# A change to a kernel

A Trainium2 kernel in Tile for eight cores. Each change is traced through the code before it is run; then its result is given, and at the end why.

## The inputs

From the reference program:

~~~python
kernel_name = 'mk_seq_postln_d1_jaxref_r8_39c0b5'
~~~

The reference program's inputs, by name, type and shape, before any split over the cores:

~~~text
L0_attn_x: bfloat16 [1, 2048, 128]
L0_attn_W_dq: bfloat16 [64, 128]
L0_attn_W_uq: bfloat16 [128, 64]
L0_attn_W_dkv: bfloat16 [64, 128]
L0_attn_W_uk: bfloat16 [128, 64]
L0_attn_W_uv: bfloat16 [128, 64]
L0_attn_W_o: bfloat16 [128, 128]
L0_ffn_w_router: bfloat16 [128, 8]
L0_ffn_wi: bfloat16 [8, 128, 512]
L0_ffn_wo: bfloat16 [8, 512, 128]
~~~

## The kernel

This version passes the check below.

~~~python
from contextlib import ExitStack
from concourse import mybir
import concourse.bass as bass
F32 = mybir.dt.float32
BF = mybir.dt.bfloat16
F16 = mybir.dt.float16
I32 = mybir.dt.int32
U32 = mybir.dt.uint32
ALU = mybir.AluOpType
AF = mybir.ActivationFunctionType
AX = mybir.AxisListType
ET = mybir.EngineType
RG = [list(range(8))]
SCALE = 8.0 ** -0.5
EPS = 1e-5
CAP = 80.0
HEAD = 155.0
TOP = 212.0
SAFE = 1e-30
def input_shard_spec():
    return {"L0_attn_W_o": (("core_a", "core_b", "hbm"), None)}
def exchange(tc, o, i, **k):
    with tc.collective(replica_groups=RG, shared_outs=[o], sems=1) as cc:
        (r,) = cc.sems
        inc = cc.remote_dma_broadcast_einops(o, i, remote_sem=r, **k)
        cc.wait_inc(r, inc, acquire=[o])
def kernel(tc, ins, outs):
    nc = tc.nc
    with tc.sbuf_pool(name="const", bufs=1) as cp, tc.sbuf_pool(name="work", bufs=1) as wp, \
            tc.psum_pool(name="ps", bufs=1) as ps:
        with ExitStack() as order:
            body(tc, nc, ins, outs[0], cp, wp, ps, order)
def body(tc, nc, ins, out, cp, wp, ps, order):
    order.enter_context(tc.manual_schedule(engines={ET.PE, ET.Activation, ET.DVE}))
    x = ins["L0_attn_x"]
    V_, A_, T_, G_ = nc.vector, nc.scalar, nc.tensor, nc.gpsimd
    def sb(shape, dt, name):
        return cp.tile(shape, dt, name=name)
    def tmp(shape, dt, name, bufs=2):
        return wp.tile(shape, dt, name=name, tag=name, bufs=bufs)
    cnt = [2]
    ring, rest = [0, 1, 2], [7]
    mcnt = [0]
    def bank(i):
        return ps.tile([128, 512], F32, name=f"bank{i}", tag=f"bank{i}", bufs=1, offset=2048 * i)
    def pair():
        i = ring[cnt[0] % len(ring)]
        cnt[0] += 1
        return i
    def stile():
        i = pair()
        return ps.tile([128, 2, 512], F32, name=f"pair{i}", tag=f"pair{i}", bufs=1, offset=4096 * i)
    def stwo():
        i = pair()
        return bank(2 * i), bank(2 * i + 1)
    def mtile():
        mcnt[0] += 1
        return bank(rest[mcnt[0] % len(rest)])
    iop = sb([128, 1], I32, "iop")
    ioc = sb([128, 128], F32, "ioc")
    wuq = sb([128, 64], BF, "wuq")
    wuk = sb([128, 64], BF, "wuk")
    wuv = sb([128, 64], BF, "wuv")
    wdq = sb([64, 128], BF, "wdq")
    wdkv = sb([64, 128], BF, "wdkv")
    wo_s = sb([16, 128], BF, "wo_s")
    xt = sb([128, 2, 8, 128], BF, "xt")
    warm = sb([128, 128], BF, "warm")
    A_.preload_act_table_set("natural_log_exp_and_others")
    nc.sync.dma_start(out=wuq[:], in_=ins["L0_attn_W_uq"][:, :])
    nc.sync.dma_start(out=wuk[:], in_=ins["L0_attn_W_uk"][:, :])
    nc.sync.dma_start(out=wdq[:], in_=ins["L0_attn_W_dq"][:, :])
    nc.sync.dma_start(out=wdkv[:], in_=ins["L0_attn_W_dkv"][:, :])
    for hf in range(2):
        nc.sync.dma_start(out=xt[:, hf], in_=x[0, 1024 * hf:1024 * hf + 1024, :].rearrange("(p j) c -> p j c", j=8))
    V_.memset(warm[:], 0.5)
    G_.iota(iop[:], [[0, 1]], base=0, channel_multiplier=1)
    G_.iota(ioc[:], [[1, 128]], base=0, channel_multiplier=0, allow_small_or_imprecise_dtypes=True)
    G_.dma_start(out=wo_s[:], in_=ins["L0_attn_W_o"][:, :])
    G_.dma_start(out=wuv[:], in_=ins["L0_attn_W_uv"][:, :])
    pid_v = V_.partition_id()
    pid_g = G_.partition_id()
    pid_s = nc.sync.partition_id()
    iopf = sb([128, 1], F32, "iopf")
    V_.tensor_copy(iopf[:], iop[:])
    idf = sb([128, 128], F32, "idf")
    V_.tensor_scalar(idf[:], ioc[:], iopf[:, 0:1], None, ALU.is_equal)
    idb = sb([128, 128], BF, "idb")
    V_.tensor_copy(idb[:], idf[:])
    PH = sb([128, 4, 32], F16, "PH")
    PL = sb([128, 4, 32], F16, "PL")
    G_.memset(PH[:], 0.0)
    G_.memset(PL[:], 0.0)
    wdqs = sb([64, 16], F32, "wdqs")
    G_.tensor_copy(wdqs[:], wdq[:, bass.ds(pid_g * 16, 16)])
    wdkv32 = sb([64, 128], F32, "wdkv32")
    G_.tensor_copy(wdkv32[:], wdkv[:])
    CP = sb([128, 4, 4, 128], F16, "CP")
    G_.memset(CP[:, 1], 0.0)
    V = sb([128, 16, 2, 9], F32, "V")
    G_.memset(V[:, :, :, 8:9], 1.0)
    qmi = sb([128, 1], I32, "qmi")
    V_.tensor_single_scalar(qmi[:], iop[:], 31, ALU.bitwise_and)
    qm = sb([128, 1], F32, "qm")
    V_.tensor_copy(qm[:], qmi[:])
    row0 = sb([128, 1], F32, "row0")
    t0 = sb([128, 1], F32, "t0")
    t1 = sb([128, 1], F32, "t1")
    mnk = sb([128, 1], F32, "mnk")
    mnq = sb([128, 1], F32, "mnq")
    idh = sb([128, 128], F16, "idh")
    hkm = sb([128, 2, 128], F16, "hkm")
    hm = sb([128, 2], F32, "hm")
    hbi = sb([128, 1], I32, "hbi")
    hb = sb([128, 1], F32, "hb")
    WSC = bank(6)
    def keep_warm(n, cols=512, dst=None):
        for _ in range(n):
            T_.matmul((WSC if dst is None else dst)[:, 0:cols], warm[:],
                      warm[:].unsqueeze(1).to_broadcast([128, cols // 128, 128]), start=True, stop=True)
    keep_warm(5)
    keep_warm(1, 128)
    m = mtile()
    T_.matmul(m[0:64, 0:128], wuq[:], idb[:], start=True, stop=True)
    T_.matmul(m[0:64, 128:192], wuq[:], wuk[:], start=True, stop=True)
    keep_warm(2)
    U = sb([64, 64], F32, "U")
    V_.tensor_copy(U[:], m[0:64, 128:192])
    uqs = sb([64, 16], BF, "uqs")
    V_.tensor_copy(uqs[:], m[0:64, bass.ds(pid_v * 16, 16)])
    V_.tensor_single_scalar(row0[:], qm[:], 0.0, ALU.is_equal)
    V_.tensor_single_scalar(t0[:], qm[:], 9.0, ALU.is_ge)
    V_.tensor_single_scalar(t1[:], qm[:], 17.0, ALU.is_ge)
    V_.tensor_single_scalar(hbi[:], iop[:], 5, ALU.logical_shift_right)
    V_.tensor_single_scalar(mnq[:], t1[:], -1.0, ALU.mult)
    V_.tensor_sub(mnk[:], t1[:], t0[:])
    V_.tensor_copy(hb[:], hbi[:])
    w = mtile()
    T_.matmul(w[0:64, 64:80], U[:], wdqs[:], start=True, stop=True)
    T_.matmul(w[:, 0:16], wdq[:], uqs[:], start=True, stop=True)
    keep_warm(1)
    kv = sb([64, 16], F32, "kv")
    V_.tensor_copy(kv[:], w[0:64, 64:80])
    V_.tensor_add(mnk[:], mnk[:], row0[:])
    for h in range(2):
        V_.tensor_single_scalar(hm[:, h:h + 1], hb[:], float(h), ALU.is_equal)
    V_.tensor_copy(idh[:], idf[:])
    T_.matmul(w[:, 16:32], wdkv32[:], kv[:], start=True, stop=True)
    w4 = w[:, 0:32].rearrange("p (g d) -> p g d", g=4).unsqueeze(2).to_broadcast([128, 4, 3, 8])
    PH4 = PH[:, :, 1:25].rearrange("p g (a d) -> p g a d", a=3)
    PL4 = PL[:, :, 1:25].rearrange("p g (a d) -> p g a d", a=3)
    V_.tensor_copy(PH4, w4)
    V_.tensor_tensor(PL4, w4, PH4, ALU.subtract)
    xT = sb([128, 2048], BF, "xT")
    def transpose_x(g, dst):
        hf, lo = g // 2, 64 * (g % 2)
        sv = dst.rearrange("c (p j) -> c j p", j=8)
        for j in range(8):
            T_.matmul(sv[:, j, :], xt[lo:lo + 64, hf, j, :], idb[lo:lo + 64, lo:lo + 64], start=True, stop=True)
    QA = sb([128, 2048], F16, "QA")
    KA = sb([128, 2048], F16, "KA")
    WT = {0: PH, 1: PL}
    def project(dst, qk, G):
        cols = slice(512 * G, 512 * G + 512)
        for n in range(2):
            for par in range(2):
                T_.matmul(dst[64 * par:64 * par + 64, :],
                          WT[n][:, 2 * qk:2 * qk + 2, :].rearrange("p h c -> p (h c)"), xT[:, cols],
                          start=n == 0, stop=n == 1)
    kxs = []
    def norm_a(blocks, nv):
        for n_, blk in enumerate(blocks):
            T_.matmul(nv[:, 32 * n_:32 * n_ + 32], xT[:, 128 * blk:128 * blk + 128], PH[:, :, 1:9],
                      start=True, stop=True)
    def norm_b(sq, nb):
        n2 = sb([128, 4, nb], F32, f"n2{len(kxs)}")
        V_.reduce_sum(n2[:].rearrange("p g b -> p b g"), sq[:].rearrange("p (b g d) -> p b g d", b=nb, g=4), axis=AX.X)
        return n2
    def norm_c(n2, nb, nv):
        T_.matmul(nv[0:2 * nb, 384:512], n2[:, 2:4, :].rearrange("p h b -> p (h b)"), idf[:], start=True, stop=True)
        km = tmp([24, 1], F32, "km")
        V_.reduce_max(km[0:2 * nb], nv[0:2 * nb, 384:512], axis=AX.X)
        return km
    def norm_d(km, nb, nv):
        T_.matmul(nv[:, 0:2 * nb], km[0:2 * nb, 0:1].to_broadcast([2 * nb, 128]), idf[0:2 * nb, 0:2 * nb],
                  start=True, stop=True)
        kx = sb([128, 2], F32, f"kx{len(kxs)}")
        V_.reduce_max(kx[:], nv[:, 0:2 * nb].rearrange("p (h b) -> p h b", h=2), axis=AX.X)
        if kxs:
            V_.tensor_tensor(kx[:], kx[:], kxs[-1][:], ALU.max)
        kxs.append(kx)
    def norm_e(n2, nb):
        b9 = tmp([128, 12, 2], F32, "b9")
        V_.scalar_tensor_tensor(b9[:, 0:nb], n2[:, 0:2, :].rearrange("p h b -> p b h"), 9.05,
                                kxs[-1][:].unsqueeze(1).to_broadcast([128, nb, 2]), ALU.mult, ALU.mult)
        bi = tmp([128, 12, 2], I32, "bi")
        V_.tensor_single_scalar(bi[:, 0:nb], b9[:, 0:nb].bitcast(I32), 1, ALU.logical_shift_right)
        bs = sb([128, nb, 2], I32, f"bs{len(kxs)}")
        V_.tensor_single_scalar(bs[:], bi[:, 0:nb], 0x1FC00000, ALU.add)
        return bs
    def sample(G, hq, dst):
        for i in range(1 if G == 0 else 0, 4):
            T_.matmul(dst[:, 128 * i:128 * i + 128], hq[:, 128 * i:128 * i + 128], hkm[:, :, 0:64],
                      start=True, stop=True)
    def sample0(hq, dst):
        T_.matmul(dst[:, 0:256], hq[:, 0:128], hkm[:].rearrange("p h k -> p (h k)"), start=True, stop=True)
        for h in range(2):
            T_.matmul(dst[:, 128 * h:128 * h + 128], idb[:], negm[:], start=False, stop=True, skip_group_check=True)
    def ref_max(cm, dst, i0):
        V_.reduce_max(cm[:, i0:4].rearrange("p i h -> p (i h)"),
                      dst[:, 128 * i0:512].rearrange("p (i h k) -> p (i h) k", i=4 - i0, h=2), axis=AX.X)
    def ref_place(G, cm, bs, b0):
        i0 = 1 if G == 0 else 0
        cr = tmp([128, 4, 2], F32, "cr")
        V_.scalar_tensor_tensor(cr[:, i0:4], bs[:].bitcast(F32)[:, b0 + i0:b0 + 4, :], -3 * (TOP + HEAD), cm[:, i0:4],
                                ALU.add, ALU.max)
        if i0:
            V_.tensor_copy(cr[:, 0, :], cm[:, 0, :])
        V_.tensor_scalar(CP[:, G].rearrange("p i (a h z) -> p i a h z", a=2, h=2)[:, :, :, :, 0],
                         cr[:].unsqueeze(2).to_broadcast([128, 4, 2, 2]), -1.0 / 3, -HEAD, ALU.mult, ALU.add)
    def place_ref(G, dst):
        for i in range(4):
            T_.matmul(dst[:, 128 * i:128 * i + 128], CP[:, G, i, :], idh[:], start=False, stop=True,
                      skip_group_check=True)
    def low(dst, hi, mn, src):
        V_.scalar_tensor_tensor(dst, hi, mn[:, 0:1], src, ALU.mult, ALU.add)
    def hik(dst, src, act):
        if act:
            A_.activation(dst, src, AF.Identity, bias=row0[:, 0:1])
        else:
            V_.tensor_scalar(dst, src, row0[:, 0:1], None, ALU.add)
    def hiq(dst, src, act):
        if act:
            A_.activation(dst, src, AF.Copy)
        else:
            V_.tensor_copy(dst, src)
    def qc(G):
        return slice(512 * G, 512 * G + 512)
    WVh = sb([128, 16], F16, "WVh")
    WVl = sb([128, 16], F16, "WVl")
    woT = sb([128, 16], BF, "woT")
    kvv = sb([64, 16], F32, "kvv")
    def value_weights_a(m):
        T_.matmul(m[:, 0:16], wo_s[:], idb[0:16, 0:16], start=True, stop=True)
        A_.activation(woT[:], m[:, 0:16], AF.Copy)
    def value_weights_b(m):
        T_.matmul(m[0:64, 16:32], wuv[:], woT[:], start=True, stop=True)
        A_.activation(kvv[:], m[0:64, 16:32], AF.Copy)
    def value_weights_c(m):
        T_.matmul(m[:, 32:48], wdkv32[:], kvv[:], start=True, stop=True)
        A_.activation(WVh[:], m[:, 32:48], AF.Copy)
        V_.tensor_tensor(WVl[:], m[:, 32:48], WVh[:], ALU.subtract)
    negm = sb([128, 128], BF, "negm")
    negT = sb([128, 128], BF, "negT")
    hk0 = sb([128, 512], F16, "hk0")
    hk1 = sb([128, 512], F16, "hk1")
    hq0 = sb([128, 512], F16, "hq0")
    hq1 = sb([128, 512], F16, "hq1")
    bk0, bq1, bx0, bx1, bx2, bx3 = bank(0), bank(1), bank(2), bank(3), bank(4), bank(5)
    nv = WSC
    transpose_x(0, bx0[:])
    A_.activation(xT[:, 0:512], bx0[:], AF.Copy)
    transpose_x(1, bx1[:])
    V_.tensor_copy(xT[:, 512:1024], bx1[:])
    bw = mtile()
    value_weights_a(bw)
    project(bk0[:], 1, 0)
    for h in range(2):
        A_.activation(hkm[:, h, :], bk0[:, 0:128], AF.Copy, scale=hm[:, h:h + 1])
    value_weights_b(bw)
    project(bq1[:], 0, 1)
    hiq(hq1[:], bq1[:], False)
    norm_a(range(8), nv)
    sq = sb([128, 256], F32, "sq8a")
    A_.activation(sq[:], nv[:, 0:256], AF.Square)
    n2 = norm_b(sq, 8)
    value_weights_c(bw)
    hik(hk0[:], bk0[:], True)
    ms = bank(3)
    sample(1, hq1, ms[:])
    km = norm_c(n2, 8, nv)
    cm1 = tmp([128, 4, 2], F32, "cm")
    ref_max(cm1, ms, 0)
    bk1 = bank(2)
    project(bk1[:], 1, 1)
    norm_d(km, 8, nv)
    keep_warm(2, dst=bw)
    bs = norm_e(n2, 8)
    ref_place(1, cm1, bs, 4)
    bq0 = WSC
    project(bq0[:], 0, 0)
    hiq(hq0[:], bq0[:], True)
    transpose_x(2, bx2[:])
    transpose_x(3, bx3[:])
    A_.activation(xT[:, 1024:1536], bx2[:], AF.Copy)
    A_.activation(xT[:, 1536:2048], bx3[:], AF.Copy)
    low(KA[:, qc(0)], hk0[:], mnk, bk0[:])
    hik(hk1[:], bk1[:], True)
    place_ref(1, bq1[:])
    keep_warm(4, dst=bw)
    low(QA[:, qc(1)], hq1[:], mnq, bq1[:])
    order.close()
    order.enter_context(tc.manual_schedule(engines={ET.PE, ET.Activation}))
    sel = sb([128, 18], F32, "sel")
    mT = sb([128, 128], F32, "mT")
    W15 = sb([128, 15, 128], BF, "W15")
    Wp = sb([128, 8, 128], BF, "Wp")
    onesb = sb([128, 128], BF, "onesb")
    epst = sb([128, 1], F32, "epst")
    wr = sb([128, 8], BF, "wr")
    wr32 = sb([128, 8], F32, "wr32")
    wrc = sb([128, 8], F32, "wrc")
    cen = sb([128, 128], F32, "cen")
    xo = sb([128, 2, 128], BF, "xo")
    wi = sb([128, 8, 512], BF, "wi")
    wo = sb([128, 8, 4, 128], BF, "wo")
    nc.sync.dma_start(out=xo[:], in_=x[0, :, :].rearrange("(T p r) c -> p T r c", T=2, r=8)[:, :, bass.ds(pid_s, 1), :])
    nc.sync.dma_start(out=wr[:], in_=ins["L0_ffn_w_router"][:, :])
    for hh in range(2):
        nc.sync.dma_start(out=wi[:, 4 * hh:4 * hh + 4, :],
                          in_=ins["L0_ffn_wi"][4 * hh:4 * hh + 4].rearrange("e h f -> h e f"))
        nc.sync.dma_start(out=wo[:, 4 * hh:4 * hh + 4, :, :],
                          in_=ins["L0_ffn_wo"][4 * hh:4 * hh + 4].rearrange("e (p f) h -> p e f h", f=4))
    G_.memset(CP[:, 0], 0.0)
    G_.tensor_scalar(negm[:], ioc[:], iopf[:, 0:1], -1e30, ALU.is_gt, ALU.mult)
    G_.tensor_scalar(negT[:], ioc[:], iopf[:, 0:1], -1e30, ALU.is_lt, ALU.mult)
    G_.tensor_scalar(mT[:], ioc[:], iopf[:, 0:1], None, ALU.is_ge)
    G_.memset(CP[:, 2:4], 0.0)
    G_.memset(epst[:], EPS)
    strict = sb([128, 128], BF, "strict")
    G_.tensor_scalar(strict[:], ioc[:], iopf[:, 0:1], None, ALU.is_gt)
    G_.tensor_copy(W15[:, 0:8, :], strict[:].unsqueeze(1).to_broadcast([128, 8, 128]))
    incl = sb([128, 128], BF, "incl")
    G_.tensor_copy(incl[:], mT[:])
    G_.tensor_copy(W15[:, 8:15, :], incl[:].unsqueeze(1).to_broadcast([128, 7, 128]))
    G_.tensor_copy(Wp[:].rearrange("p s q -> p (s q)"),
                   W15[:].rearrange("p s q -> p (s q)")[:, bass.ds(pid_g * 128, 1024)])
    G_.memset(onesb[:], 1.0)
    G_.tensor_copy(wr32[:], wr[:])
    G_.tensor_single_scalar(cen[:], idf[:], 1.0 / 128, ALU.subtract)
    tgt = sb([128, 1], F32, "tgt")
    def consts():
        V_.tensor_scalar(hbi[:], iop[:], 5, 1, ALU.logical_shift_right, ALU.bitwise_and)
        V_.tensor_copy(hb[:], hbi[:])
        V_.scalar_tensor_tensor(tgt[:], hb[:], 9.0, qm[:], ALU.mult, ALU.add)
        V_.scalar_tensor_tensor(tgt[:], t0[:], -100.0, tgt[:], ALU.mult, ALU.add)
        V_.tensor_scalar(sel[:], ioc[:, 0:18], tgt[:, 0:1], None, ALU.is_equal)
    def router_const():
        m = mtile()
        T_.matmul(m[:, 0:8], cen[:], wr32[:], start=True, stop=True)
        V_.tensor_copy(wrc[:], m[:, 0:8])
    def values(b0, nb, m=None):
        m = mtile() if m is None else m
        for n_ in range(nb):
            blk = b0 + n_
            for n, W_ in enumerate((WVh, WVl)):
                T_.matmul(m[:, 16 * n_:16 * n_ + 16], xT[:, 128 * blk:128 * blk + 128], W_[:], start=n == 0, stop=n == 1)
        V_.tensor_copy(V[:, b0:b0 + nb, :, 0:8], m[:, 0:16 * nb].rearrange("p (b h d) -> p b h d", b=nb, h=2))
    st = {}
    def late_q(G):
        m = mtile()
        project(m[:], 0, G)
        q32 = tmp([128, 512], F32, "q32")
        V_.tensor_copy(q32[:], m[:])
        hq_ = tmp([128, 512], F16, "hql")
        G_.tensor_copy(hq_[:], q32[:])
        G_.tensor_tensor(QA[:, qc(G)], hq_[:], mnq[:, 0:1].to_broadcast([128, 512]), ALU.mult)
        qp = sb([128, 512], F16, f"qp{G}")
        G_.tensor_tensor(qp[:], QA[:, qc(G)], q32[:], ALU.add)
        st["hq%d" % G], st["qp%d" % G] = hq_, qp
    def late_place(G):
        m = mtile()
        for i in range(4):
            T_.matmul(m[:, 128 * i:128 * i + 128], CP[:, G, i, :], idh[:], start=True, stop=True)
        V_.tensor_tensor(QA[:, qc(G)], m[:], st["qp%d" % G][:], ALU.add)
    def late_k(G):
        m = mtile()
        hk_ = tmp([128, 512], F16, "hkl", 1)
        project(m[:], 1, G)
        hik(hk_[:], m[:], False)
        low(KA[:, qc(G)], hk_[:], mnk, m[:])
    def late_sample_a(G):
        cm = tmp([128, 4, 2], F32, "cm")
        m = mtile()
        sample(G, st["hq%d" % G], m[:])
        ref_max(cm, m, 0)
        st["cm"] = cm
    def late_sample_b(G, b0):
        ref_place(G, st["cm"], st["bs8"], b0)
    def late_sample(G, b0):
        late_sample_a(G)
        late_sample_b(G, b0)
    def group0_a():
        cm = tmp([128, 4, 2], F32, "cm")
        m, m0 = mtile(), bank(3)
        sample(0, hq0, m[:])
        sample0(hq0, m0)
        ref_max(cm, m, 1)
        V_.reduce_max(cm[:, 0, :], m0[:, 0:256].rearrange("p (h k) -> p h k", h=2), axis=AX.X)
        ref_place(0, cm, bs, 0)
        low(KA[:, qc(1)], hk1[:], mnk, bk1[:])
    def group0_b():
        place_ref(0, bq0[:])
        low(QA[:, qc(0)], hq0[:], mnq, bq0[:])
    def norm8_a():
        m = mtile()
        norm_a(range(8, 16), m[:])
        nqk = tmp([128, 256], F32, "nqk")
        V_.tensor_copy(nqk[:], m[:, 0:256])
        sq = sb([128, 256], F32, "sq8b")
        V_.tensor_tensor(sq[:], nqk[:], nqk[:], ALU.mult)
        st["sq8"] = sq
    def norm8_c():
        st["n8"] = norm_b(st["sq8"], 8)
        st["km"] = norm_c(st["n8"], 8, mtile())
    def norm8_d():
        norm_d(st["km"], 8, mtile())
        st["bs8"] = norm_e(st["n8"], 8)
    st["yt"] = WSC
    def units(G):
        full = [[[(j, 0, 512, 0)], [(j + 1, 0, 512, 0)]] for j in range(0, 4 * G, 2)]
        return full + [[[(4 * G, 0, 512, 0)], [(4 * G + 1, 128, 384, 0)]],
                       [[(4 * G + 2, 256, 256, 0), (4 * G + 3, 384, 128, 256)]]]
    def scores(G, unit, exact=False):
        ts = [stile() for _ in unit]
        for t, tile_ in zip(ts, unit):
            for (j, off, wdt, col) in tile_:
                for h in range(2):
                    r = 32 * (2 * (j % 2) * (len(tile_) == 1) + h)
                    T_.matmul(t[:, h, col:col + wdt], KA[r:r + 32, 128 * j:128 * j + 128],
                              QA[r:r + 32, 512 * G + off:512 * G + off + wdt], start=True, stop=True)
                if (j == 0 and G == 0) or (exact and j >= 4 * G):
                    for h in range(2):
                        T_.matmul(t[:, h, col:col + 128], idb[:], negT[:], start=False, stop=True, skip_group_check=True)
        Ps = []
        for t, tile_ in zip(ts, unit):
            wtot = sum(c[2] for c in tile_)
            P = tmp([128, 2, 512], F32, "P", 9)
            A_.activation(P[:, :, 0:wtot], t[:, :, 0:wtot], AF.Exp, scale=SCALE)
            Ps.append(P)
        return Ps
    def mask(G, unit, Ps):
        for P, tile_ in zip(Ps, unit):
            for (j, off, wdt, col) in tile_:
                if j >= 4 * G and j > 0:
                    G_.tensor_tensor(P[:, :, col:col + 128], P[:, :, col:col + 128],
                                     mT[:].unsqueeze(1).to_broadcast([128, 2, 128]), ALU.mult)
    def pv(G, unit, Ps):
        yt = st["yt"]
        for P, tile_ in zip(Ps, unit):
            for (j, off, wdt, col) in tile_:
                for h in range(2):
                    r = 32 * (2 * (j % 2) + h)
                    T_.matmul(yt[r:r + 9, off:off + wdt], V[:, j, h, :], P[:, h, col:col + wdt],
                              start=j < 2, stop=j >= 4 * G + 2)
    Y = sb([128, 2, 8, 16], F32, "Y")
    def finish_a(G, last):
        yt = st["yt"]
        if last:
            ysb = [tmp([128, 256], F32, "ysb%d" % a)[:] for a in range(2)]
            V_.tensor_copy(ysb[0], yt[:, 0:256])
            A_.activation(ysb[1], yt[:, 256:512], AF.Copy)
        else:
            y_ = tmp([128, 512], F32, "ysb")
            V_.tensor_copy(y_[:], yt[:])
            ysb = [y_[:, 256 * a:256 * a + 256] for a in range(2)]
        if G == 1:
            V_.memset(yt[64:128, 0:128], 0.0)
        st["ysb"] = ysb
    okc = sb([128, 2], F32, "okc")
    def finish_b(G, exact=False):
        b = G % 2
        ysb = st["ysb"]
        m = mtile()
        mv = m[:, 0:144].rearrange("p (s c) -> p s c", s=8)
        for a in range(2):
            yv = ysb[a].rearrange("p (t s) -> p s t", s=8)
            for S in range(8):
                p0 = 64 * b + 32 * a
                T_.matmul(mv[p0:p0 + 32, S, :], yv[:, S, :], sel[:], start=True, stop=True)
        rng = slice(64 * b, 64 * b + 64)
        mvh = mv[rng].rearrange("p s (h c) -> p s h c", h=2)
        rec = tmp([128, 8, 2], F32, "rec")
        V_.reciprocal(rec[rng], mvh[:, :, :, 8])
        yn = tmp([128, 8, 16], F32, "yn")
        V_.tensor_tensor(yn[rng].rearrange("p s (h d) -> p s h d", h=2), mvh[:, :, :, 0:8],
                         rec[rng].unsqueeze(3).to_broadcast([64, 8, 2, 8]), ALU.mult)
        exchange(tc, Y[rng, G // 2], yn[rng], rearrange="R p S c -> S p R c")
        if not exact:
            ok = tmp([128, 8, 2], F32, "ok")
            V_.tensor_single_scalar(ok[rng], mvh[:, :, :, 8], SAFE, ALU.is_ge)
            V_.tensor_reduce(okc[rng, G // 2:G // 2 + 1], ok[rng].rearrange("p s h -> p (s h)"), axis=AX.X, op=ALU.min)
    def ln_apply(dst, z, mv, r):
        V_.tensor_scalar(dst, z, mv[:, 0:1], r[:, 0:1], ALU.subtract, ALU.mult)
    x1 = sb([128, 2, 128], F32, "x1")
    OUT = sb([128, 2, 128], BF, "OUT")
    ALLO = sb([128, 2, 8, 128], BF, "ALLO")
    mo = [dict(), dict()]
    def moe_z(T):
        z = tmp([128, 128], F32, "z")
        zs = tmp([128, 1], F32, "zs")
        V_.scalar_tensor_tensor(z[:], Y[:, T].rearrange("p r c -> p (r c)"), 1.0, xo[:, T, :], ALU.mult, ALU.add,
                                accum_out=zs[:])
        m = bank(0) if T else mtile()
        T_.matmul(m[:, 0:128], z[:], idf[:], start=True, stop=True)
        mo[T].update(z=z, zm=m, zs=zs)
    def moe_zc(T):
        z, zs = mo[T]["z"], mo[T]["zs"]
        nm = tmp([128, 1], F32, "nm")
        V_.tensor_single_scalar(nm[:], zs[:], -1.0 / 128, ALU.mult)
        zc = tmp([128, 128], F32, "zc")
        V_.tensor_scalar(zc[:], z[:], nm[:, 0:1], None, ALU.add)
        zT = tmp([128, 128], F32, "zT")
        V_.tensor_copy(zT[:], mo[T]["zm"][:, 0:128])
        m = bank(2) if T else mtile()
        T_.matmul(m[:, 0:128], zc[:], idf[:], start=True, stop=True)
        xTb = tmp([128, 128], BF, "xTb")
        if T == 1:
            A_.activation(xTb[:], m[:, 0:128], AF.Copy)
        else:
            V_.tensor_copy(xTb[:], m[:, 0:128])
        mo[T].update(zc=zc, zT=zT, xTb=xTb)
    def moe_logits(T, split=False):
        m = mtile()
        T_.matmul(m[:, 0:8], mo[T]["zT"][:], wrc[:], start=True, stop=True)
        lg = m
        mx = tmp([128, 8], F32, "mx")
        ix = tmp([128, 8], U32, "ix")
        V_.max_with_indices(mx[:], ix[:], lg[:, 0:8])
        mk18 = tmp([128, 2, 9], BF, "mk")
        mk = mk18[:, :, 0:8]
        V_.tensor_tensor(mk18[:, :, 8], okc[:, 0:1].to_broadcast([128, 2]), okc[:, T:T + 1].to_broadcast([128, 2]),
                         ALU.mult)
        V_.tensor_tensor(mk, ioc[:, 0:8].unsqueeze(1).to_broadcast([128, 2, 8]),
                         ix[:, 0:2].unsqueeze(2).to_broadcast([128, 2, 8]), ALU.is_equal)
        MA = tmp([128, 8, 18], BF, "MA")
        exchange(tc, MA[:], mk18[:].rearrange("p k e -> p (k e)"), repeat="R p c -> S p R c")
        mo[T].update(MA=MA, mk=mk, mx=mx)
        if not split:
            moe_ln(T)
    def moe_ln(T):
        moe_ln_a(T)
        moe_ln_b(T)
        moe_ln_c(T)
    def moe_ln_a(T):
        s6 = tmp([128, 6], F32, "ln1s")
        V_.bn_stats(s6[:], mo[T]["zc"][:])
        mv = tmp([128, 2], F32, "ln1m")
        V_.bn_aggr(mv[:], s6[:])
        mo[T]["lnm"] = mv
    def moe_ln_b(T):
        lnv = tmp([128, 1], F32, "ln1l")
        A_.activation(lnv[:], mo[T]["lnm"][:, 1:2], AF.Ln, bias=epst[:, 0:1])
        r = tmp([128, 1], F32, "ln1r")
        A_.activation(r[:], lnv[:], AF.Exp, scale=-0.5)
        mo[T]["lnr"] = r
    def moe_ln_c(T):
        ln_apply(x1[:, T, :], mo[T]["zc"][:], mo[T]["lnm"], mo[T]["lnr"])
    def moe_gates(T, split=False):
        mx, mk, r = mo[T]["mx"], mo[T]["mk"], mo[T]["lnr"]
        nmx = tmp([128, 1], F32, "nmx")
        V_.tensor_scalar(nmx[:], mx[:, 0:1], r[:, 0:1], -1.0, ALU.mult, ALU.mult)
        ex = tmp([128, 8], F32, "ex")
        sm = tmp([128, 1], F32, "sm")
        A_.activation(ex[:], mx[:], AF.Exp, bias=nmx[:, 0:1], scale=r[:, 0:1], accum_out=sm[:])
        mo[T].update(ex=ex, sm=sm)
        if not split:
            moe_gates_b(T)
    def moe_gates_b(T):
        ex, sm, mk, r = mo[T]["ex"], mo[T]["sm"], mo[T]["mk"], mo[T]["lnr"]
        rs = tmp([128, 1], F32, "rs")
        V_.reciprocal(rs[:], sm[:])
        gt = tmp([128, 2], F32, "gt")
        V_.tensor_scalar(gt[:], ex[:, 0:2], rs[:, 0:1], r[:, 0:1], ALU.mult, ALU.mult)
        gm = tmp([128, 2, 8], F32, "gm")
        V_.tensor_tensor(gm[:], mk, gt[:].unsqueeze(2).to_broadcast([128, 2, 8]), ALU.mult)
        mo[T]["gm"] = gm
    bad = sb([1, 1], I32, "bad")
    def moe_pos(T):
        MA, gm = mo[T]["MA"], mo[T]["gm"]
        pos = mtile()
        for k in range(8):
            T_.matmul(pos[:, 0:17], Wp[:, k, :], MA[:, 7 - k, 0:17], start=k == 0, stop=k == 7)
        for k in range(8):
            T_.matmul(pos[:, 9:18], onesb[:], MA[:, k, 0:9], start=False, stop=True, skip_group_check=True)
        cb2 = tmp([128, 16], F32, "cb2")
        V_.scalar_tensor_tensor(cb2[:].rearrange("p (k e) -> p k e", k=2),
                                pos[:, 0:18].rearrange("p (k e) -> p k e", k=2)[:, :, 0:8], CAP, gm[:],
                                ALU.is_lt, ALU.mult)
        cb = tmp([128, 8], F32, "cb")
        V_.tensor_add(cb[:], cb2[:, 0:8], cb2[:, 8:16])
        mo[T]["cb"] = cb
        if T == 1:
            V_.tensor_scalar(bad[:], pos[0:1, 17:18], -1.0, 1024.0, ALU.mult, ALU.add)
    def ffn_in(T, e, hp, act):
        for f in range(4):
            if T == 1:
                T_.matmul(hp[:, 128 * f:128 * f + 128], wi[:, e, f::4], mo[T]["xTb"][:], start=True, stop=True)
                continue
            for q in range(4):
                T_.matmul(hp[32 * q:32 * q + 32, 128 * f:128 * f + 128], wi[:, e, 128 * q + f:128 * q + 128:4],
                          mo[T]["xTb"][:], start=True, stop=True)
        hT = tmp([128, 512], BF, "hT%d" % T, 6)
        if act:
            A_.activation(hT[:], hp, AF.Relu)
        else:
            V_.tensor_relu(hT[:], hp)
        mo[T]["h%d" % e] = hT
    def ffn_out(T, e, o):
        hT = mo[T]["h%d" % e]
        for f in range(4):
            if T == 1:
                T_.matmul(o, hT[:, 128 * f:128 * f + 128], wo[:, e, f, :], start=f == 0, stop=f == 3)
                continue
            for q in range(4):
                T_.matmul(o[32 * q:32 * q + 32], hT[:, 128 * f + 32 * q:128 * f + 32 * q + 32], wo[:, e, f, :],
                          start=f == 0, stop=f == 3)
    def combine(T, e, o):
        if e == 0:
            mo[T]["acc"] = tmp([128, 128], F32, "acc")
        acc = mo[T]["acc"]
        V_.scalar_tensor_tensor(acc[:], o, mo[T]["cb"][:, e:e + 1], x1[:, T, :] if e == 0 else acc[:], ALU.mult, ALU.add)
    def moe_end(T):
        moe_end_a(T)
        moe_end_b(T)
    def moe_end_a(T):
        acc = mo[T]["acc"]
        s6 = tmp([128, 6], F32, "ln2s")
        V_.bn_stats(s6[:], acc[:])
        mv = tmp([128, 2], F32, "ln2m")
        V_.bn_aggr(mv[:], s6[:])
        ac = tmp([128, 128], F32, "ac")
        V_.tensor_scalar(ac[:], acc[:], mv[:, 0:1], None, ALU.subtract)
        mo[T].update(ac=ac, mv2=mv)
    def moe_end_b(T):
        lnv = tmp([128, 1], F32, "ln2l")
        A_.activation(lnv[:], mo[T]["mv2"][:, 1:2], AF.Ln, bias=epst[:, 0:1])
        r = tmp([128, 1], F32, "ln2r")
        A_.activation(r[:], lnv[:], AF.Exp, scale=-0.5)
        A_.activation(OUT[:, T, :], mo[T]["ac"][:], AF.Copy, scale=r[:, 0:1])
        exchange(tc, ALLO[:, T], OUT[:, T, :], repeat="R p c -> S p R c")
        nc.sync.dma_start(out=out[0, 1024 * T:1024 * T + 1024, :].rearrange("(p r) c -> p (r c)", r=8),
                          in_=ALLO[:, T].rearrange("p r c -> p (r c)"))
    def ffn0_in(e, act=False):
        m = mtile()
        ffn_in(0, e, m[:], act)
    def ffn0_out(*es, split=False):
        m = mtile()
        for n_, e in enumerate(es):
            ffn_out(0, e, m[:, 128 * n_:128 * n_ + 128])
        def comb():
            for n_, e in enumerate(es):
                combine(0, e, m[:, 128 * n_:128 * n_ + 128])
        if not split:
            comb()
        return comb
    def ffn_all(T, between=lambda: None):
        O = (bank(4), bank(5), WSC)
        def o1(e):
            b, n_ = ((0, e), (1, e - 3), (2, e - 5))[(e >= 3) + (e >= 5)]
            return O[b][:, 128 * n_:128 * n_ + 128]
        moe_logits(T, True)
        ffn_in(T, 0, bank(3)[:], True)
        ffn_in(T, 1, bank(0)[:], True)
        moe_gates(T, True)
        moe_ln_c(T)
        ffn_in(T, 2, bank(2)[:], True)
        ffn_in(T, 3, bank(1)[:], False)
        moe_gates_b(T)
        ffn_out(T, 0, o1(0))
        ffn_out(T, 1, o1(1))
        ffn_in(T, 4, bank(3)[:], True)
        ffn_in(T, 5, bank(0)[:], False)
        ffn_out(T, 2, o1(2))
        ffn_in(T, 6, bank(2)[:], True)
        between()
        ffn_in(T, 7, bank(1)[:], False)
        ffn_out(T, 3, o1(3))
        moe_pos(T)
        for e in range(4, 8):
            ffn_out(T, e, o1(e))
        cb = mo[T]["cb"]
        tt = tmp([128, 3, 128], F32, "tt", 1)
        for e in range(3):
            A_.activation(tt[:, e, :], o1(e), AF.Copy, scale=cb[:, e:e + 1])
        G_.tensor_tensor(tt[:, 1, :], tt[:, 1, :], tt[:, 2, :], ALU.add)
        acc = tmp([128, 128], F32, "acc1")
        acc2 = tmp([128, 128], F32, "acc2")
        for e in range(3, 8):
            a = (acc2, acc)[e % 2]
            V_.scalar_tensor_tensor(a[:], o1(e), cb[:, e:e + 1],
                                    x1[:, T, :] if e == 3 else tt[:, 0, :] if e == 4 else a[:], ALU.mult, ALU.add)
        V_.tensor_tensor(acc2[:], acc2[:], tt[:, 1, :], ALU.add)
        V_.tensor_tensor(acc[:], acc[:], acc2[:], ALU.add)
        mo[T]["acc"] = acc
    def L(f, *a):
        return lambda: f(*a)
    steps = [(G, u) for G in (1, 0, 2, 3) for u in units(G)]
    def warm0(n):
        return lambda: keep_warm(n, dst=WSC)
    fills = {
        0: ([group0_a], [L(values, 0, 8)]),
        1: ([group0_b], [L(late_q, 2)]),
        2: ([], [norm8_a]),
        3: ([consts], [norm8_c]),
        4: ([norm8_d, L(late_sample_a, 2)], [L(late_sample_b, 2, 0)]),
        5: ([L(late_place, 2)], []),
        6: ([], [L(late_q, 3)]),
        7: ([L(finish_b, 1)], [router_const, L(late_k, 2)]),
        8: ([L(finish_b, 0)], [L(values, 8, 8)]),
        9: ([], [L(moe_z, 0), L(late_sample, 3, 4)]),
        10: ([], [L(moe_zc, 0), L(late_place, 3)]),
        11: ([], [L(moe_logits, 0), L(ffn0_in, 0)]),
        12: ([], [L(moe_gates, 0), L(ffn0_in, 1), L(ffn0_in, 2)]),
        13: ([], [L(moe_pos, 0), L(ffn0_out, 0, 1), L(late_k, 3)]),
        14: ([L(finish_b, 2)], [L(ffn0_in, 3)]),
        15: ([], [L(ffn0_out, 2, 3), L(ffn0_in, 4)]),
        16: ([], [L(ffn0_in, 5)]),
    }
    N = len(steps)
    K2 = 4
    Pq = {}
    nxt = 0
    for k in range(N + 2):
        if k == K2:
            ring[:], rest[:] = [0, 1], [7, 4, 5]
        if k < N:
            Pq[k] = scores(*steps[k], exact=k >= N - 2)
        if 0 < k <= N - 2:
            p = k - 1
            mask(*steps[p], Pq[p])
        for f in fills.get(k, ([], []))[0]:
            f()
        while nxt < N and nxt + (3 if k <= 6 else 2) <= k:
            G, u = steps[nxt]
            pv(G, u, Pq.pop(nxt))
            nxt += 1
            if nxt == N or steps[nxt][0] != G:
                finish_a(G, nxt == N)
        for f in fills.get(k, ([], []))[1]:
            f()
    rest[:] = [7, 4, 5]
    order.close()
    order.enter_context(tc.manual_schedule(engines={ET.PE, ET.Activation, ET.DVE}))
    finish_b(3)
    ffn0_in(6, True)
    ffn0_in(7, True)
    c45 = ffn0_out(4, 5, split=True)
    c67 = ffn0_out(6, 7, split=True)
    keep_warm(2)
    c45()
    rest[:] = [7]
    moe_z(1)
    keep_warm(1, 256)
    moe_zc(1)
    moe_ln_a(1)
    moe_ln_b(1)
    c67()
    keep_warm(1, 256)
    ffn_all(1, L(moe_end, 0))
    moe_end(1)
    order.close()
    order.enter_context(tc.manual_schedule(engines={ET.PE, ET.Activation}))
    flag = nc.values_load(bad[0:1, 0:1], min_val=0, max_val=1024)
    with tc.If(flag > 0):
        cm = sb([128, 4, 2, 5], F32, "cmx")
        for G in range(4):
            V_.memset(cm[:], -1e30)
            for i in range(4):
                q0 = 512 * G + 128 * i
                for n_, k0 in enumerate(range(0, q0 + 128, 512)):
                    wd = min(512, q0 + 128 - k0)
                    for h in range(2):
                        t = bank(h)
                        T_.matmul(t[:, 0:wd], QA[32 * h:32 * h + 32, q0:q0 + 128], KA[32 * h:32 * h + 32, k0:k0 + wd],
                                  start=True, stop=True)
                        if k0 + wd == q0 + 128:
                            T_.matmul(t[:, wd - 128:wd], idb[:], negm[:], start=False, stop=True,
                                      skip_group_check=True)
                        V_.reduce_max(cm[:, i, h, n_:n_ + 1], t[:, 0:wd], axis=AX.X)
            cr = tmp([128, 4, 2], F32, "cr")
            V_.reduce_max(cr[:], cm[:], axis=AX.X)
            V_.tensor_scalar(CP[:, G].rearrange("p i (a h z) -> p i a h z", a=2, h=2)[:, :, :, :, 0],
                             cr[:].unsqueeze(2).to_broadcast([128, 4, 2, 2]), -1.0, None, ALU.mult)
            m = mtile()
            for i in range(4):
                T_.matmul(m[:, 128 * i:128 * i + 128], CP[:, G, i, :], idh[:], start=True, stop=True)
            V_.tensor_tensor(QA[:, qc(G)], m[:], QA[:, qc(G)], ALU.add)
        for G in (1, 0, 2, 3):
            for unit in units(G):
                pv(G, unit, scores(G, unit, True))
            finish_a(G, False)
            finish_b(G, True)
        for T in range(2):
            moe_z(T)
            moe_zc(T)
            moe_ln_a(T)
            moe_ln_b(T)
            ffn_all(T)
            moe_end(T)
~~~

## The check

Each version is built for the chip and then run in the instruction-level simulator with its race detector on. The run must end, and the outputs must be finite and agree with the reference within bounds. A version can fail by a data race, a semaphore race, a deadlock, NaN or inf, wrong values, a read of memory that it has not written, or a refusal by the build. The simulator fills memory that was never written with NaN and refuses most reads of bytes that still belong to an earlier tile. Tile gives a tile its slot at its first write; tiles of one tag take their slots in the order in which the code first writes them, while other ready work may be reordered; a deadlock over slots is found when the kernel is built.

## Change 1, to the kernel above

~~~diff
--- before.py
+++ after.py
@@ -158,14 +158,15 @@
         for j in range(8):
             T_.matmul(sv[:, j, :], xt[lo:lo + 64, hf, j, :], idb[lo:lo + 64, lo:lo + 64], start=True, stop=True)
     QA = sb([128, 2048], F16, "QA")
-    KA = sb([128, 2048], F16, "KA")
+    KA = sb([128, 1024], F16, "KA")
     WT = {0: PH, 1: PL}
     def project(dst, qk, G):
         cols = slice(512 * G, 512 * G + 512)
         for n in range(2):
             for par in range(2):
-                T_.matmul(dst[64 * par:64 * par + 64, :],
-                          WT[n][:, 2 * qk:2 * qk + 2, :].rearrange("p h c -> p (h c)"), xT[:, cols],
+                T_.matmul(dst[64 * par:64 * par + 64, 0:256] if qk else dst[64 * par:64 * par + 64, :],
+                          WT[n][:, 2 * qk:2 * qk + 2, :].rearrange("p h c -> p (h c)"),
+                          xT[:, cols].rearrange("p (a t c) -> p t a c", t=2, c=128)[:, par] if qk else xT[:, cols],
                           start=n == 0, stop=n == 1)
     kxs = []
     def norm_a(blocks, nv):
@@ -252,8 +253,8 @@
         V_.tensor_tensor(WVl[:], m[:, 32:48], WVh[:], ALU.subtract)
     negm = sb([128, 128], BF, "negm")
     negT = sb([128, 128], BF, "negT")
-    hk0 = sb([128, 512], F16, "hk0")
-    hk1 = sb([128, 512], F16, "hk1")
+    hk0 = sb([128, 256], F16, "hk0")
+    hk1 = sb([128, 256], F16, "hk1")
     hq0 = sb([128, 512], F16, "hq0")
     hq1 = sb([128, 512], F16, "hq1")
     bk0, bq1, bx0, bx1, bx2, bx3 = bank(0), bank(1), bank(2), bank(3), bank(4), bank(5)
@@ -275,7 +276,7 @@
     A_.activation(sq[:], nv[:, 0:256], AF.Square)
     n2 = norm_b(sq, 8)
     value_weights_c(bw)
-    hik(hk0[:], bk0[:], True)
+    hik(hk0[:], bk0[:, 0:256], True)
     ms = bank(3)
     sample(1, hq1, ms[:])
     km = norm_c(n2, 8, nv)
@@ -294,8 +295,8 @@
     transpose_x(3, bx3[:])
     A_.activation(xT[:, 1024:1536], bx2[:], AF.Copy)
     A_.activation(xT[:, 1536:2048], bx3[:], AF.Copy)
-    low(KA[:, qc(0)], hk0[:], mnk, bk0[:])
-    hik(hk1[:], bk1[:], True)
+    low(KA[:, 0:256], hk0[:], mnk, bk0[:, 0:256])
+    hik(hk1[:], bk1[:, 0:256], True)
     place_ref(1, bq1[:])
     keep_warm(4, dst=bw)
     low(QA[:, qc(1)], hq1[:], mnq, bq1[:])
@@ -375,10 +376,10 @@
         V_.tensor_tensor(QA[:, qc(G)], m[:], st["qp%d" % G][:], ALU.add)
     def late_k(G):
         m = mtile()
-        hk_ = tmp([128, 512], F16, "hkl", 1)
+        hk_ = tmp([128, 256], F16, "hkl", 1)
         project(m[:], 1, G)
-        hik(hk_[:], m[:], False)
-        low(KA[:, qc(G)], hk_[:], mnk, m[:])
+        hik(hk_[:], m[:, 0:256], False)
+        low(KA[:, 256 * G:256 * G + 256], hk_[:], mnk, m[:, 0:256])
     def late_sample_a(G):
         cm = tmp([128, 4, 2], F32, "cm")
         m = mtile()
@@ -398,7 +399,7 @@
         ref_max(cm, m, 1)
         V_.reduce_max(cm[:, 0, :], m0[:, 0:256].rearrange("p (h k) -> p h k", h=2), axis=AX.X)
         ref_place(0, cm, bs, 0)
-        low(KA[:, qc(1)], hk1[:], mnk, bk1[:])
+        low(KA[:, 256:512], hk1[:], mnk, bk1[:, 0:256])
     def group0_b():
         place_ref(0, bq0[:])
         low(QA[:, qc(0)], hq0[:], mnq, bq0[:])
@@ -426,8 +427,8 @@
         for t, tile_ in zip(ts, unit):
             for (j, off, wdt, col) in tile_:
                 for h in range(2):
-                    r = 32 * (2 * (j % 2) * (len(tile_) == 1) + h)
-                    T_.matmul(t[:, h, col:col + wdt], KA[r:r + 32, 128 * j:128 * j + 128],
+                    r = 32 * (2 * (j % 2) + h)
+                    T_.matmul(t[:, h, col:col + wdt], KA[r:r + 32, 128 * (j // 2):128 * (j // 2) + 128],
                               QA[r:r + 32, 512 * G + off:512 * G + off + wdt], start=True, stop=True)
                 if (j == 0 and G == 0) or (exact and j >= 4 * G):
                     for h in range(2):
@@ -443,8 +444,9 @@
         for P, tile_ in zip(Ps, unit):
             for (j, off, wdt, col) in tile_:
                 if j >= 4 * G and j > 0:
-                    G_.tensor_tensor(P[:, :, col:col + 128], P[:, :, col:col + 128],
-                                     mT[:].unsqueeze(1).to_broadcast([128, 2, 128]), ALU.mult)
+                    (V_ if G == 3 and j >= 14 else G_).tensor_tensor(
+                        P[:, :, col:col + 128], P[:, :, col:col + 128], mT[:].unsqueeze(1).to_broadcast([128, 2, 128]),
+                        ALU.mult)
     def pv(G, unit, Ps):
         yt = st["yt"]
         for P, tile_ in zip(Ps, unit):
@@ -456,14 +458,12 @@
     Y = sb([128, 2, 8, 16], F32, "Y")
     def finish_a(G, last):
         yt = st["yt"]
+        y_ = tmp([128, 512], F32, "ysb")
         if last:
-            ysb = [tmp([128, 256], F32, "ysb%d" % a)[:] for a in range(2)]
-            V_.tensor_copy(ysb[0], yt[:, 0:256])
-            A_.activation(ysb[1], yt[:, 256:512], AF.Copy)
+            A_.activation(y_[:], yt[:], AF.Copy)
         else:
-            y_ = tmp([128, 512], F32, "ysb")
             V_.tensor_copy(y_[:], yt[:])
-            ysb = [y_[:, 256 * a:256 * a + 256] for a in range(2)]
+        ysb = [y_[:, 256 * a:256 * a + 256] for a in range(2)]
         if G == 1:
             V_.memset(yt[64:128, 0:128], 0.0)
         st["ysb"] = ysb
@@ -725,8 +725,8 @@
         if k == K2:
             ring[:], rest[:] = [0, 1], [7, 4, 5]
         if k < N:
-            Pq[k] = scores(*steps[k], exact=k >= N - 2)
-        if 0 < k <= N - 2:
+            Pq[k] = scores(*steps[k])
+        if 0 < k <= N:
             p = k - 1
             mask(*steps[p], Pq[p])
         for f in fills.get(k, ([], []))[0]:
@@ -763,21 +763,25 @@
     order.enter_context(tc.manual_schedule(engines={ET.PE, ET.Activation}))
     flag = nc.values_load(bad[0:1, 0:1], min_val=0, max_val=1024)
     with tc.If(flag > 0):
-        cm = sb([128, 4, 2, 5], F32, "cmx")
+        cm = sb([128, 4, 2, 10], F32, "cmx")
         for G in range(4):
             V_.memset(cm[:], -1e30)
             for i in range(4):
                 q0 = 512 * G + 128 * i
-                for n_, k0 in enumerate(range(0, q0 + 128, 512)):
-                    wd = min(512, q0 + 128 - k0)
-                    for h in range(2):
-                        t = bank(h)
-                        T_.matmul(t[:, 0:wd], QA[32 * h:32 * h + 32, q0:q0 + 128], KA[32 * h:32 * h + 32, k0:k0 + wd],
-                                  start=True, stop=True)
-                        if k0 + wd == q0 + 128:
-                            T_.matmul(t[:, wd - 128:wd], idb[:], negm[:], start=False, stop=True,
-                                      skip_group_check=True)
-                        V_.reduce_max(cm[:, i, h, n_:n_ + 1], t[:, 0:wd], axis=AX.X)
+                nb = q0 // 128 + 1
+                for par in range(2):
+                    np_ = (nb + 1 - par) // 2
+                    for n_, b0 in enumerate(range(0, np_, 4)):
+                        wd = 128 * min(4, np_ - b0)
+                        for h in range(2):
+                            t = bank(h)
+                            r = 64 * par + 32 * h
+                            T_.matmul(t[:, 0:wd], QA[r:r + 32, q0:q0 + 128], KA[r:r + 32, 128 * b0:128 * b0 + wd],
+                                      start=True, stop=True)
+                            if (nb - 1) % 2 == par and 128 * b0 + wd == 128 * np_:
+                                T_.matmul(t[:, wd - 128:wd], idb[:], negm[:], start=False, stop=True,
+                                          skip_group_check=True)
+                            V_.reduce_max(cm[:, i, h, 5 * par + n_:5 * par + n_ + 1], t[:, 0:wd], axis=AX.X)
             cr = tmp([128, 4, 2], F32, "cr")
             V_.reduce_max(cr[:], cm[:], axis=AX.X)
             V_.tensor_scalar(CP[:, G].rearrange("p i (a h z) -> p i a h z", a=2, h=2)[:, :, :, :, 0],
~~~

### Trace

1. The diff, hunk by hunk.
 - `KA` goes from 2048 to 1024 columns. `project` with `qk=1` writes 256 columns per half, parity `par` of the blocks to partitions `64*par..`.
 - `hk0`, `hk1` and `hkl` shrink to 256 columns, and the `hik` and `low` slices follow.
 - `scores` uses `r = 32 * (2 * (j % 2) + h)` for every tile and column `128 * (j // 2)`; its tiles are the `pair` banks.
 - `mask` uses VectorE when `G == 3 and j >= 14`.
 - `finish_a` uses one `ysb` tile, evacuated by ScalarE when last.
 - The main loop drops `exact` and masks up to `k = N`.
 - The fallback under `tc.If` loops over parities; `cmx` has 10 slots.

2. `project`. `xT[:, cols]` has 512 columns; `"p (a t c) -> p t a c"` gives a=2, t=2, c=128, and `[:, par]` gives [128, 2, 128], 256 moving columns against an output of [64, 256]. `keep_warm` already pairs a three-dimensional moving operand with a flat output. For G=0, par=0 holds blocks 0 and 2, par=1 blocks 1 and 3. Each half is opened by `start=n == 0` and continued by n=1. The two halves are different column tiles on the same 128 rows, so their bits lie in different quadrants. Columns 256:512 stay unwritten, and every reader now stays within `0:256`. The step finds nothing.

3. Does `hkm` still hold block 0? It reads `bk0[:, 0:128]`: rows 0-63 are block 0, rows 64-127 now block 1. `hm` was computed with `hb = iop >> 5`, which is 2 or 3 on rows 64-127, so the scale there is 0 for both heads. Finite values times 0 give 0, so the sample is as before. `consts` rewrites `hb`, not `hm`.

4. `KA` indices. Block j = 4G+2a+par lies at column 256G+128a = 128*(j//2), partitions 64*par+32h. Block 0: column 0, rows 0/32. Block 7: j//2=3, column 384, rows 64/96, written by `low(KA[:, 256:512], ...)` in `group0_a` at k=0 and needed at k=3. Block 15: column 896, inside `late_k(3)`'s 768:1024, written at k=13. With N = 4+2+6+8 = 20, that block is scored at k=19. `QA` holds every head in both halves because the query branch of `project` still writes both. All bytes are written before their read.

5. `scores`, row positions. In `units`, the last unit of each G is a single tile `[(4 * G + 2, 256, 256, 0), (4 * G + 3, 384, 128, 256)]`. Other tiles hold one block. The old expression multiplied by `(len(tile_) == 1)`, so both blocks of the double tile started at rows 0/32.
 Trip k=3 (G=1, j=6 and 7), with `t` one `stile()` whose two banks are `t[:, 0]` and `t[:, 1]`:
 - j=6, h=0: r=0, first bank, columns 0:256.
 - j=6, h=1: r=32, second bank, columns 0:256.
 - j=7, h=0: r=64, first bank, columns 256:384.
 - j=7, h=1: r=96, second bank, columns 256:384.
 Can the first and third be in flight together? Their K is 32 and their row groups differ. The Trainium skill's TensorE page says matmuls in distinct row groups run concurrently, starting about 4 ns apart, while a 256-column matmul streams far longer than that. The output covers all 128 partitions, so both write the same bank and quadrants.

6. What orders the third after the first? Both are TensorE instructions on one tile, so only queue order stands between them; the ScalarE `Exp` comes after all four. The PSUM page says different row tiles may not access one bank at the same time, that software must synchronise them, and that two such writes into one bank × quadrant raise a collision or give wrong sums. Disjoint columns do not help. Nothing printed between `j=6` and `j=7` reads the bank or makes a full-row matmul. The `negT` matmuls, with K=128, are issued only for `j == 0 and G == 0` or for `exact`, neither true here. The suspicion stands.

7. Does the unchanged code have the same pattern somewhere harmless? `transpose_x` starts at `lo` 0 or 64, but its two positions go to different banks, `bx0` and `bx2` for 0, `bx1` and `bx3` for 64. Single-block tiles of odd and even j take separate `stile()` calls. `pv` and `finish_b` use K=128 and differ only in column tile. The pattern is therefore new at the double tile, and it recurs for G = 1, 0, 2 and 3.

8. `mask` and the loop. At k=N=20, p=19 and `Pq[19]` is still present, since pv takes 18 at k=20 and 19 at k=21. The j=14 and j=15 masks run on VectorE with SBUF operands both starting at partition 0, which is legal. The last diagonal tiles now rely on the multiplicative mask, as G=2's do with the same reference headroom. This closes.

9. `finish_a`. `ysb` holds two slots of [128, 512] F32. Four groups in sequence use it, each consumed by `finish_b`. The ScalarE copy reads `yt[:]` after the last pv, and the unwritten corner for G=1 is still memset. For G=3 all of `yt` has been written by earlier blocks. This closes.

10. Fallback. np_ is at most 8, so n_ is at most 1 and slots are 0, 1, 5 and 6 of 10; the rest hold -1e30. For nb=1, par=1 the range is empty. Parities reuse `bank(h)` from different rows, but a VectorE `reduce_max` of each result separates them, so that reuse is ordered.

11. Weighing. Layout, shapes, masks and slots all close. The one fault is the double tile in `scores`: row tiles 0 and 64 into one bank, and 32 and 96 into the other, with nothing between them. It is first met at k=3 for G=1. The forecast is a PSUM bank conflict reported as a race; the remaining doubt is whether the detector counts two matmuls of one queue.

Verdict before the run: it fails with a data race (chance of passing: 24 in 100).

### Result

The version failed with a data race.

~~~text
concourse.bass_interp.WorkerRaceCondition: Worker process crashed during simulation: 1 (exit code 1), 2 (exit code 1), 3 (exit code 1), 4 (exit code 1), 5 (exit code 1), 6 (exit code 1), 7 (exit code 1), 8 (exit code 1)
Worker 1 raised bass_rust.PsumBankConflict: PSUM bank conflict (core 0): PE WRITE(pair2_472) and the earlier PE WRITE(pair2_472) both use PSUM bank 4, partitions 0-31, and nothing orders them: the earlier instruction is PE instruction #275 and engine PE is only synchronized with PE instructions through #249. PSUM collision: two Tensor Engine matmuls from different row tiles (stationary operands at SBUF partitions 0 and 64, tiling mode 32x128) write the same PSUM bank quadrant (partitions 0-127 and 0-127) without ordering. The PE array runs different row tiles of one tiling mode concurrently; o [cut]
Prior Instruction I-473 :  PE Matmult wait:S[Activation_88]>=16 out=[dt.float32@pair2_472_set:[[1024, 128], [1, 256]]] in=[dt.float16@QA_202_set+768:[[2048, 32], [1, 256]], dt.float16@KA_203_set+384:[[1024, 32], [1, 128]]] start_tensor_calc=True stop_tensor_calc=True tile_size=(32, 128) tile_position=(0, 0) ldweights=False  layer=timed_kernel
Current Instruction I-475 :  PE Matmult out=[dt.float32@pair2_472_set+256:[[1024, 128], [1, 128]]] in=[dt.float16@QA_202_set+131968:[[2048, 32], [1, 128]], dt.float16@KA_203_set+65920:[[1024, 32], [1, 128]]] start_tensor_calc=True stop_tensor_calc=True tile_size=(32, 128) tile_position=(64, 0) ldweights=False  layer=timed_kernel
Prior Instruction Traceback:
File "kernel.py", line 32, in kernel
body(tc, nc, ins, outs[0], cp, wp, ps, order)
File "kernel.py", line 728, in body
Pq[k] = scores(*steps[k])
File "kernel.py", line 431, in scores
T_.matmul(t[:, h, col:col + wdt], KA[r:r + 32, 128 * (j // 2):128 *
~~~

## Trying a fix

Steps 5 and 6 found this fault. The message's `pair2_472`, bank 4, holds block 6 from `tile_position=(0, 0)` (I-473) and block 7 from `(64, 0)` (I-475), at column 256. The `units` list must give each block its own pair, for every G; the compact `KA` stays.

~~~diff
--- before.py
+++ after.py
@@ -422,5 +422,5 @@
         full = [[[(j, 0, 512, 0)], [(j + 1, 0, 512, 0)]] for j in range(0, 4 * G, 2)]
         return full + [[[(4 * G, 0, 512, 0)], [(4 * G + 1, 128, 384, 0)]],
-                       [[(4 * G + 2, 256, 256, 0), (4 * G + 3, 384, 128, 256)]]]
+                       [[(4 * G + 2, 256, 256, 0)], [(4 * G + 3, 384, 128, 0)]]]
     def scores(G, unit, exact=False):
         ts = [stile() for _ in unit]
~~~

Each bank of a score tile now receives the score matmuls of one row tile, and a later use of the pair waits for the `Exp` that reads it. Every unit now takes two `P` tiles; at most four units are live before `pv`, so eight of nine slots are used. N stays 20. The changed pair rotation at k=3 and the unmasked exponentials of the last units are the remaining risks, both small beside the closed fault. Chance of passing: 85 in 100.

The patched version passed the check.

The pass bears out the cause: the patch cures the fault in the simulator (it was not run on a chip), giving up the shared tile and its one `Exp` per last unit for a second pair and a second `P` slot. "must give each block its own pair" asks too much: blocks of one parity keep one row tile per head, and 4G+3 would fit beside 4G+1 in `units`, 384+128=512 columns.

## Why change 1 failed

The deciding rule is in the message and on the Trainium skill's PSUM page: different row tiles of one tiling mode must not write one bank × quadrant at the same time, disjoint columns included. In the kernel before the change, `(len(tile_) == 1)` put both blocks on the same row tile for each head. A chip would be harmed too: the page measures error 1004 at four or more columns per matmul, and these have 256 and 128.

The trace in hindsight. The forecast was right; steps 5 and 6 decided it. Step 9 is false on two side points. It speaks of an unwritten corner for G=1, but G=1's blocks 0 and 1 write all 512 columns of their rows. The memset issued after G=1's copy clears rows 64 to 127, columns 0:128, for G=0, whose block 1 starts at column 128. Step 9 also says that earlier blocks had written all of `yt`: `pv` writes only `yt[r:r+9]`, nine rows of each 32, and the other rows, outside the corner that the memset clears, hold what `project(bq0[:], 0, 0)` and `place_ref(0, bq0[:])` left in the same bank. Neither point touches the verdict. The result settles the doubt left in step 11: the detector does count two matmuls of one queue when they write one bank × quadrant from different row tiles of one tiling mode and nothing orders them. The double tiles of the later groups were not reached in the failing run, and the patched version has none.

To carry over. When a change moves a matmul's operands to other SBUF start partitions, check for each PSUM tile that takes several matmuls that no two from different row tiles of one tiling mode write one bank × quadrant with only queue order between them, even at disjoint columns.
